# A change to a kernel

A Trainium2 kernel in Tile for eight cores. Each change is traced through the code before it is run; then its result is given, and at the end why.

## The inputs

The reference program's inputs, by name, type and shape, before any split over the cores:

~~~text
x: bfloat16 [4, 512, 64, 64]
L0_conv_wq: bfloat16 [128, 512]
L0_conv_bq: bfloat16 [128]
L0_conv_wk: bfloat16 [128, 512]
L0_conv_bk: bfloat16 [128]
L0_conv_wv: bfloat16 [128, 512]
L0_conv_bv: bfloat16 [128]
L0_conv_wo: bfloat16 [512, 128]
L0_conv_bo: bfloat16 [512]
L1_conv_W1: bfloat16 [128, 512]
L1_conv_s1: bfloat16 [128]
L1_conv_b1: bfloat16 [128]
L1_conv_Wr: bfloat16 [32, 128]
L1_conv_sr: bfloat16 [32]
L1_conv_br: bfloat16 [32]
L1_conv_Ws: bfloat16 [392, 32]
L1_conv_bs: bfloat16 [392]
L1_conv_W3: bfloat16 [512, 128]
L1_conv_s3: bfloat16 [512]
L1_conv_b3: bfloat16 [512]
~~~

## The kernel

This version passes the check below.

~~~python
import ml_dtypes
import numpy as np
import concourse.bass as bass
import concourse.tile as tile
from concourse import mybir
from concourse.libnrt import ArmIdentity, get_dma_mask_from_physical
BF = mybir.dt.bfloat16
F32 = mybir.dt.float32
ACT = mybir.ActivationFunctionType
ALU = mybir.AluOpType
ENG = mybir.EngineType
ALL = [list(range(8))]
PIECES = [[(0, 8)], [(29, 3), (8, 1)], [(25, 4), (9, 4)], [(13, 8)], [(21, 2)], [(23, 2)]]
SLOT = {}
for _p in PIECES:
    for _r0, _n in _p:
        for _r in range(_r0, _r0 + _n):
            SLOT[_r] = len(SLOT)
IN_SBUF = (2, 3, 4, 5, 6)
def input_shard_spec():
    return {"x": (("core_a", "core_b"), None, None, None)}
def kernel(tc, ins, outs):
    nc = tc.nc
    out = outs[0]
    by_logical = {a.logical: a.pa for a in (ArmIdentity(k, n=128) for k in range(128))}
    gm = np.zeros((128, 2), np.float32)
    gm[:, 0] = (np.arange(128) % 32) < 16
    gm[:, 1] = 1 - gm[:, 0]
    hm = np.zeros((2, 128, 2), np.float32)
    hm[0, :, 1] = 1.0
    hm[1, :, 0] = 1.0
    ident_d = nc.inline_tensor(np.eye(128).astype(ml_dtypes.bfloat16), name="ident_d")
    gm_d = nc.inline_tensor(gm, name="gm_d")
    hm_d = nc.inline_tensor(hm, name="hm_d")
    ctxs = []
    def enter(c):
        ctxs.append(c)
        return c.__enter__()
    sb = enter(tc.sbuf_pool(name="sb", bufs=1))
    wk = enter(tc.sbuf_pool(name="wk", bufs=2))
    pS = enter(tc.tile_pool(name="pS", bufs=3, space=bass.MemoryType.PSUM))
    pA = enter(tc.tile_pool(name="pA", bufs=1, space=bass.MemoryType.PSUM))
    pM = enter(tc.tile_pool(name="pM", bufs=3, space=bass.MemoryType.PSUM))
    dr = enter(tc.tile_pool(name="dr", bufs=1, space=bass.MemoryType.DRAM))
    lands = [sb.tile([128, 7, 1024], BF, name=f"land{c}") if c in IN_SBUF
             else dr.tile([7, 128, 1024], BF, name=f"land{c}") for c in range(8)]
    def land(u, q):
        return lands[u][:, q, :] if u in IN_SBUF else lands[u][q]
    K = [sb.tile([128, 2048], BF, name=f"K{i}") for i in range(2)]
    Vx = [sb.tile([128, 16, 129], BF, name=f"Vx{i}") for i in range(2)]
    ysend = sb.tile([128, 2, 192], BF, name="ysend")
    yrecv = sb.tile([128, 2, 192], BF, name="yrecv")
    yrecv2 = sb.tile([128, 2, 192], BF, name="yrecv2")
    mine = sb.tile([1, 8], BF, name="mine")
    every = sb.tile([1, 8, 8], BF, name="every")
    lands2 = [dr.tile([7, 128, 1024], BF, name=f"again{c}") for c in range(8)]
    cc = enter(tc.collective(replica_groups=ALL, shared_outs=[l[:] for l in lands] + [K[1][:], Vx[1][:], yrecv[:], yrecv2[:], every[:]] + [l[:] for l in lands2], sems=40))
    SK, SV, SY, SF, SY2, SU2 = cc.sems[34:40]
    WAVES = (((1, 2, 4), 16 * 2 + 8), ((3, 5, 6), 16 + 8 * 2), ((7,), 8))
    ONE = ((tuple(range(1, 8)), 16 * 3 + 8 * 4),)
    HALVED = ()
    arrive = {}
    free = list(cc.sems[:34])
    for u_ in range(8):
        arrive[u_, None] = [(ranks, n, free.pop(0)) for ranks, n in (WAVES if u_ >= 2 and u_ < 7 else ONE)]
        if u_ in HALVED:
            first, *later = arrive[u_, None]
            arrive[u_, 0] = [first]
            arrive[u_, 1] = [(*first[:2], free.pop(0)), *((ranks, 2 * n, sm) for ranks, n, sm in later)]
    hs = nc.sync.partition_id() % 2
    xin = ins["x"][0].rearrange("(t p) h w -> p t (h w)", p=128)
    ident = sb.tile([128, 128], BF, name="ident")
    def load(name, shape, src, eng=None):
        t = sb.tile(shape, BF, name=name)
        (eng or nc.scalar).dma_start(t[:], src)
        return t
    x_sb = sb.tile([128, 4, 2048], BF, name="x_sb")
    def load_x(r0, n):
        nc.sync.dma_start(x_sb[:, :, r0 * 64:(r0 + n) * 64], xin[:, :, bass.ds(hs * 2048 + r0 * 64, n * 64)])
    wk_n = load("wk_n", [128, 512], ins["L0_conv_wk"][:, :])
    nc.scalar.dma_start(ident[:], ident_d[:, :])
    load_x(0, 8)
    wq_n = load("wq_n", [128, 512], ins["L0_conv_wq"][:, :])
    wv_n = load("wv_n", [128, 512], ins["L0_conv_wv"][:, :])
    for r0 in (24, 8, 16):
        load_x(r0, 8)
    def vec(name, n, key, eng=None):
        if n <= 128:
            return load(name, [n, 1], ins[key].rearrange("(p o) -> p o", o=1), eng or nc.gpsimd)
        return load(name, [128, n // 128], ins[key].rearrange("(t p) -> p t", p=128), eng or nc.gpsimd)
    bk = vec("bk", 128, "L0_conv_bk")
    bvb = load("bvb", [128, 128], ins["L0_conv_bv"].rearrange("(o d) -> o d", o=1).broadcast_to([128, 128]), nc.gpsimd)
    bq = vec("bq", 128, "L0_conv_bq")
    w1_n = load("w1_n", [128, 512], ins["L1_conv_W1"][:, :], nc.sync)
    wo_n = load("wo_n", [128, 4, 128], ins["L0_conv_wo"].rearrange("(t p) d -> p t d", p=128), nc.sync)
    w3_n = load("w3_n", [128, 4, 128], ins["L1_conv_W3"].rearrange("(t p) d -> p t d", p=128), nc.sync)
    wr_n = load("wr_n", [32, 128], ins["L1_conv_Wr"][:, :], nc.gpsimd)
    ws_n = sb.tile([98, 4, 97], BF, name="ws_n")
    nc.gpsimd.memset(ws_n[:], 0.0)
    for o in (0, 64):
        nc.gpsimd.dma_start(ws_n[:, :, o:o + 32], ins["L1_conv_Ws"].rearrange("(t p) d -> p t d", p=98))
        nc.gpsimd.dma_start(ws_n[:, :, o + 32:o + 33], ins["L1_conv_bs"].rearrange("(t p o) -> p t o", p=98, o=1))
    s1 = vec("s1", 128, "L1_conv_s1", nc.scalar)
    b1 = vec("b1", 128, "L1_conv_b1", nc.scalar)
    sr = vec("sr", 32, "L1_conv_sr", nc.scalar)
    brr = sb.tile([97, 1], BF, name="brr")
    nc.gpsimd.memset(brr[:], 1.0)
    for o in (0, 64):
        nc.scalar.dma_start(brr[o:o + 32, :], ins["L1_conv_br"].rearrange("(p o) -> p o", o=1))
    bo = vec("bo", 512, "L0_conv_bo", nc.sync)
    s3 = vec("s3", 512, "L1_conv_s3", nc.sync)
    b3 = vec("b3", 512, "L1_conv_b3", nc.sync)
    gmask = sb.tile([128, 2], F32, name="gmask")
    nc.sync.dma_start(gmask[:], gm_d[:, :])
    hmask = sb.tile([128, 2], F32, name="hmask")
    nc.sync.dma_start(hmask[:], hm_d[bass.ds(hs, 1), :, :].rearrange("o p f -> (o p) f"))
    def f32c(name, t):
        o = sb.tile(list(t.shape), F32, name=name)
        nc.gpsimd.tensor_copy(o[:], t[:])
        return o
    def transp4(name, src_aps, width):
        n = len(src_aps)
        ps = pM.tile([128, 4, 128], BF, name="m")
        o = sb.tile([128, n, src_aps[0].shape[0]], BF, name=name)
        for i, a in enumerate(src_aps):
            nc.tensor.transpose(ps[:width, i, :a.shape[0]], a, ident[:a.shape[0], :a.shape[0]])
        nc.vector.tensor_copy(o[:width], ps[:width, :n, :src_aps[0].shape[0]])
        return o
    bk32 = f32c("bk32", bk)
    bq32 = f32c("bq32", bq)
    nc.gpsimd.memset(Vx[0][:, :, 128:129], 1.0)
    Q = sb.tile([128, 2048], BF, name="Q")
    zr = sb.tile([128, 16, 1], F32, name="zr")
    ones = sb.tile([128, 8], BF, name="ones")
    nc.gpsimd.memset(ones[:], 1.0)
    def proj(dst, wT, px, bias):
        ps = pM.tile([128, 512], F32, name="m")
        for t in range(4):
            nc.tensor.matmul(ps[:], wT[:, t, :], x_sb[:, t, px:px + 512], start=(t == 0), stop=(t == 3))
        nc.scalar.activation(dst[:, px:px + 512], ps[:], ACT.Identity, bias=bias[:, 0:1])
    def qproj(r0):
        ps = pM.tile([128, 512], F32, name="m")
        for t in range(4):
            nc.tensor.matmul(ps[:], wqT[:, t, :], x_sb[:, t, r0 * 64:r0 * 64 + 512], start=(t == 0), stop=(t == 3))
        i = 0
        while i < 8:
            n = 1
            while i + n < 8 and SLOT[r0 + i + n] == SLOT[r0 + i] + n:
                n += 1
            d = SLOT[r0 + i] * 64
            nc.scalar.activation(Q[:, d:d + n * 64], ps[:, i * 64:(i + n) * 64], ACT.Identity, bias=bq32[:, 0:1])
            i += n
    def vproj(px):
        ps = pM.tile([128, 4, 128], F32, name="m")
        for i in range(4):
            for t in range(4):
                nc.tensor.matmul(ps[:, i, :], x_sb[:, t, px + i * 128:px + (i + 1) * 128], wvT[:, t, :],
                                 start=(t == 0), stop=(t == 3))
        bv4 = bvb[:].rearrange("p (o d) -> p o d", o=1).broadcast_to([128, 4, 128])
        nc.vector.tensor_tensor(Vx[0][:, px // 128:px // 128 + 4, 0:128], ps[:], bv4, ALU.add)
    def to_sibling(dst, src, sem, n=16):
        for arm in tc.SwitchCoreId([ENG.Pool], n=128):
            t = by_logical[arm.logical ^ 1]
            m = get_dma_mask_from_physical(arm.pa.phys, t.phys)
            assert bin(m).count("1") == n
            cc.remote_dma(dst, src, remote_sem=sem, pid=t.pnc, routing_id=t.rid, dma_engine_mask=m)
        cc.wait_inc(sem, n, acquire=[dst])
    ms = tc.manual_schedule(engines={ENG.PE})
    ms.__enter__()
    zeros = sb.tile([128, 512], BF, name="zeros")
    nc.vector.memset(zeros[:], 0.0)
    def warm(n, w=512):
        ps = pS.tile([128, 512], F32, name="S")
        for _ in range(n):
            nc.tensor.matmul(ps[:, :w], zeros[:, 0:128], zeros[:, :w], start=True, stop=True)
    warm(8)
    transposed = {}
    for nm, w in (("wkT", wk_n), ("wqT", wq_n), ("wvT", wv_n)):
        transposed[nm] = transp4(nm, [w[:, i * 128:(i + 1) * 128] for i in range(4)], 128)
    wkT, wqT, wvT = transposed["wkT"], transposed["wqT"], transposed["wvT"]
    warm(3)
    proj(K[0], wkT, 0, bk32)
    qproj(0)
    proj(K[0], wkT, 24 * 64, bk32)
    vproj(0)
    proj(K[0], wkT, 8 * 64, bk32)
    vproj(24 * 64)
    proj(K[0], wkT, 16 * 64, bk32)
    to_sibling(K[1][:], K[0][:], SK)
    vproj(8 * 64)
    vproj(16 * 64)
    to_sibling(Vx[1][:], Vx[0][:], SV)
    w = {}
    w1s = sb.tile([128, 512], BF, name="w1s")
    w3s = sb.tile([128, 4, 128], BF, name="w3s")
    wrs = sb.tile([32, 128], BF, name="wrs")
    wrT = sb.tile([128, 97], BF, name="wrT")
    wowT = sb.tile([128, 128], BF, name="wowT")
    bias1 = sb.tile([128, 1], F32, name="bias1")
    bias_o = sb.tile([128, 4], F32, name="bias_o")
    wsp = sb.tile([97, 4, 192], BF, name="wsp")
    nc.gpsimd.memset(wrT[:], 0.0)
    nc.gpsimd.memset(wsp[:], 0.0)
    s1f, b1f, srf, s3f = (f32c(n, t) for n, t in (("s1f", s1), ("b1f", b1), ("srf", sr), ("s3f", s3)))
    brf = f32c("brf", brr)
    nc.vector.tensor_scalar(w1s[:], w1_n[:], s1f[:, 0:1], None, ALU.mult)
    for i in range(4):
        nc.vector.tensor_scalar(w3s[:, i, :], w3_n[:, i, :], s3f[:, i:i + 1], None, ALU.mult)
    nc.vector.tensor_scalar(wrs[:], wr_n[:], srf[:, 0:1], None, ALU.mult)
    nc.vector.tensor_tensor(bias_o[:], bo[:], b3[:], ALU.add)
    def w_a():
        w["w1sT"] = transp4("w1sT", [w1s[:, i * 128:(i + 1) * 128] for i in range(4)], 128)
    def w_b():
        w["woT"] = transp4("woT", [wo_n[:, i, :] for i in range(4)], 128)
    def w_c():
        w["w3sT"] = transp4("w3sT", [w3s[:, i, :] for i in range(4)], 128)
    def w_d():
        ps = pM.tile([128, 128], BF, name="m")
        nc.tensor.transpose(ps[:, 0:32], wrs[:], ident[:32, :32])
        for o in (0, 64):
            nc.vector.tensor_copy(wrT[:, o:o + 32], ps[:, 0:32])
    def w_e():
        ps = pM.tile([128, 512], F32, name="m")
        for t in range(4):
            nc.tensor.matmul(ps[:, 0:128], wo_n[:, t, :], w["w1sT"][:, t, :], start=(t == 0), stop=(t == 3))
        nc.vector.tensor_copy(wowT[:], ps[:, 0:128])
    def w_f():
        ps = pM.tile([128, 512], F32, name="m")
        for t in range(4):
            nc.tensor.matmul(ps[:, 0:1], w["w1sT"][:, t, :], bo[:, t:t + 1], start=(t == 0), stop=(t == 3))
        nc.vector.tensor_tensor(bias1[:], ps[:, 0:1], b1f[:], ALU.add)
    def w_g():
        ps = pM.tile([128, 4, 128], BF, name="m")
        for i in range(4):
            nc.tensor.transpose(ps[:97, i, :98], ws_n[:, i, :], ident[:98, :98])
        for g in range(8):
            p0 = 64 * (g // 4)
            nc.vector.tensor_copy(
                wsp[p0:p0 + 33, g % 4, 23:135].rearrange("p (i j) -> p i j", j=16)[:, :, 0:7],
                ps[p0:p0 + 33, g // 2, (g % 2) * 49:(g % 2) * 49 + 49].rearrange("p (i j) -> p i j", i=7))
    def w_q(r0):
        return lambda: qproj(r0)
    WEIGHTS = [w_q(24), w_q(8), w_a, w_b, w_e, w_f, w_c, w_q(16), w_d, w_g]
    ypad = sb.tile([128, 38, 72], BF, name="ypad")
    nc.gpsimd.memset(ypad[:], 0.0)
    Y2 = sb.tile([128, 8, 38, 16], BF, name="Y2")
    O = sb.tile([128, 2048], BF, name="O")
    LAG = 3
    pend = []
    norm = {}
    def steps(pi):
        runs = PIECES[pi]
        n = sum(nr for _, nr in runs) * 64
        q = Q[:, SLOT[runs[0][0]] * 64:SLOT[runs[0][0]] * 64 + n]
        nq = n // 128
        per = 512 // n
        accs = []
        def step(k0):
            S = pS.tile([128, per, n], F32, name="S")
            kb = K[k0 // 16]
            for k in range(per):
                kk = (k0 + k) % 16
                nc.tensor.matmul(S[:, k, :], kb[:, kk * 128:(kk + 1) * 128], q, start=True, stop=True)
            P = wk.tile([128, per, n], BF, name="P", bufs=5)
            nc.scalar.activation(P[:], S[:], ACT.Exp)
            def av():
                if k0 == 0:
                    accs.extend(pA.tile([128, 2, 256], F32, name=f"acc{i}") for i in range((nq + 1) // 2))
                for k in range(per):
                    kt = k0 + k
                    for i in range(nq):
                        nc.tensor.matmul(accs[i // 2][:, i % 2, 0:129], P[:, k, i * 128:(i + 1) * 128], Vx[kt // 16][:, kt % 16, :],
                                         start=(kt == 0 and i % 2 == 0), stop=(kt == 31), skip_group_check=True)
                if k0 + per == 32:
                    ons = []
                    for h in range((nq + 1) // 2):
                        m = min(2, nq - 2 * h)
                        i0 = SLOT[runs[0][0]] // 2 + 2 * h
                        rz = zr[:, i0:i0 + m, :]
                        nc.vector.reciprocal(rz, accs[h][:, :m, 128:129])
                        for i in range(m):
                            on = wk.tile([128, 128], BF, name="on", bufs=8)
                            if h:
                                nc.scalar.activation(on[:], accs[h][:, i, 0:128], ACT.Copy, scale=zr[:, i0 + i, :])
                            else:
                                nc.vector.tensor_scalar(on[:], accs[h][:, i, 0:128], zr[:, i0 + i, :], None, ALU.mult)
                            ons.append(on)
                    norm[pi] = ons
            pend.append(av)
            if len(pend) > LAG:
                pend.pop(0)()
        return [lambda k0=k0: step(k0) for k0 in range(0, 32, per)]
    def drain():
        while pend:
            pend.pop(0)()
    def o_q(pi):
        def f():
            ps = pM.tile([128, 512], BF, name="m")
            for i, on in enumerate(norm[pi]):
                nc.tensor.transpose(ps[:, i * 128:(i + 1) * 128], on[:], ident[:])
            o = 0
            for r0, nr in PIECES[pi]:
                nc.vector.tensor_copy(O[:, r0 * 64:(r0 + nr) * 64], ps[:, o * 64:(o + nr) * 64])
                o += nr
        return f
    def spread(p0, p1):
        for o in range(2):
            src = ypad[:, p0:p1, 8 * o:8 * o + 64].rearrange("p r (t w) -> p t r w", w=16)
            dst = Y2[:, :, p0:p1, :].rearrange("p (t o) r w -> p o t r w", o=2)[:, o]
            nc.vector.tensor_copy(dst, src)
    def y_q(r0, nr, after=None):
        px, n = r0 * 64, nr * 64
        st = {}
        def f0():
            st["ps"] = ps = pM.tile([128, 512], F32, name="m")
            for t in range(4):
                nc.tensor.matmul(ps[:, :n], w["w1sT"][:, t, :], x_sb[:, t, px:px + n], start=(t == 0), stop=False)
        def f1():
            ps = st["ps"]
            nc.tensor.matmul(ps[:, :n], wowT[:], O[:, px:px + n], start=False, stop=True)
            nc.vector.tensor_scalar(ypad[:, 3 + r0:3 + r0 + nr, 3:67], ps[:, :n].rearrange("p (r w) -> p r w", w=64),
                                    bias1[:, 0:1], 0.0, ALU.add, ALU.max)
            spread(3 + r0, 3 + r0 + nr)
            if after:
                after()
        return [f0, f1]
    bands = {}
    band_tiles = {}
    def band_q(parts, tail=False):
        nt = sum(nr for _, nr in parts) * 4
        if parts[0] not in band_tiles:
            band_tiles[parts[0]] = (sb.tile([97, 16, nt], BF, name=f"tt{parts[0][0]}"),
                                    sb.tile([128, 8, 16, nt], BF, name=f"band{parts[0][0]}"))
        tt, band = band_tiles[parts[0]]
        t0 = 0
        res = []
        for r0, nr in parts:
            def f(r0=r0, nr=nr, t0=t0):
                nb = nr // 2
                n = nr * 64
                ps = pM.tile([128, 512], F32, name="m")
                nc.tensor.matmul(ps[:97, :n], wrT[:], ypad[:, 3 + r0:3 + r0 + nr, 3:67], start=True, stop=True)
                for ra in range(2):
                    src = ps[:97, :n].rearrange("p (b a t w) -> p a b t w", b=nb, a=2, t=8)[:, ra]
                    dst = tt[:, ra * 8:(ra + 1) * 8, t0:t0 + nb * 8].rearrange("p w (b t) -> p b t w", b=nb)
                    nc.vector.tensor_scalar(dst, src, brf[:, 0:1], 0.0, ALU.add, ALU.max)
            res.append(f)
            for b in range(nr // 2):
                bands[r0 // 2 + b] = (band, t0 + b * 8)
            t0 += nr * 4
        na = 16 if nt <= 32 else 8
        for p in range(4):
            for a0 in range(0, 16, na):
                def g(p=p, a0=a0):
                    shape = [128, na, nt]
                    if tail == 2 and p % 2:
                        pss = [pS.tile(shape, F32, name="S") for _ in range(2)]
                    else:
                        pss = [pM.tile(shape, F32, name="m"),
                               pA.tile(shape, F32, name="acc1") if tail else pM.tile(shape, F32, name="m")]
                    for a in range(na):
                        s = 23 - ((a0 + a) // 8) * 16 - (a0 + a) % 8
                        for qd in range(2):
                            nc.tensor.matmul(pss[qd][:, a, :], wsp[64 * qd:64 * qd + 33, p, s:s + 128],
                                             tt[64 * qd:64 * qd + 33, a0 + a, :], start=True, stop=True, tile_position=(64 * qd, 0))
                    nc.vector.tensor_copy(band[:, p, a0:a0 + na, :], pss[0][:])
                    nc.scalar.copy(band[:, 4 + p, a0:a0 + na, :], pss[1][:])
                res.append(g)
        return res
    def out_view(q, u):
        b, h = q // 2, q % 2
        return out[b].rearrange("(t p) (e r) w -> e p t (r w)", p=128, e=16)[h * 8 + u]
    def unit_q(u, tail=False, send_to=None):
        st = {}
        def window(r):
            rb = 2 * u + r
            pool, name = (pS, "S") if u == 5 and r == 0 else (pM, "m")
            ps = pool.tile([128, 8, 128], BF, name=name)
            for t in range(8):
                nc.tensor.transpose(ps[:, t, :], Y2[:, t, 2 * rb:2 * rb + 8, :].rearrange("p r w -> p (r w)"), ident[:])
            st[r] = yw = wk.tile([128, 8, 128], BF, name="yw", bufs=4)
            if tail and r:
                nc.scalar.copy(yw[:], ps[:])
            else:
                nc.vector.tensor_copy(yw[:], ps[:])
        def main(r):
            if r == 0:
                st["ps"] = pM.tile([128, 2, 256], F32, name="m")
            ps = st["ps"]
            band, t0 = bands[2 * u + r]
            for t in range(8):
                for j in range(4):
                    o = ps[32 * j:32 * j + 32, :, r * 128:(r + 1) * 128].rearrange(
                        "p g (a w) -> p g a w", a=2)[:, :, :, 8 * t:8 * t + 8]
                    nc.tensor.matmul(o, st[r][:, t, 32 * j:32 * j + 32],
                                     band[:, 2 * j:2 * j + 2, :, t0 + t].rearrange("p g a -> p (g a)"),
                                     start=True, stop=True, tile_position=(0, 32 * j))
            if r == 1:
                st["inv"] = inv = wk.tile([128, 256], BF, name="inv", bufs=3)
                tmp = wk.tile([128, 256], F32, name="tmp")
                if tail:
                    nc.scalar.activation(tmp[:], ps[:, 0, :], ACT.Copy, scale=gmask[:, 0:1])
                else:
                    nc.vector.tensor_scalar(tmp[:], ps[:, 0, :], gmask[:, 0:1], None, ALU.mult)
                nc.vector.scalar_tensor_tensor(inv[:], ps[:, 1, :], gmask[:, 1:2], tmp[:], ALU.mult, ALU.add)
        def attn_proj(oh):
            px = u * 256
            pool, name = ((pA, "acc0"), (pS, "S"))[oh] if tail and u < 6 else ((pM, "m"), (pS, "S"))[oh] if tail else (pM, "m")
            st[2 + oh] = ps = pool.tile([128, 2, 256], F32, name=name)
            for o in range(2):
                ob = 2 * oh + o
                nc.tensor.matmul(ps[:, o, :], w["woT"][:, ob, :], O[:, px:px + 256], start=(o == 0), stop=False,
                                 skip_group_check=True)
                if tail and not o:
                    nc.tensor.matmul(ps[:, o, :], ident[:], x_sb[:, ob, px:px + 256], start=False, stop=False,
                                     skip_group_check=True)
        halved = tail and u in HALVED
        def inv_proj(oh):
            px = u * 256
            if halved:
                st["osb"] = osb = wk.tile([128, 2, 256], BF, name=f"osb{oh}", bufs=3)
            elif oh == 0:
                st["osb"] = osb = wk.tile([128, 4, 256], BF, name="osb", bufs=3)
            else:
                osb = st["osb"]
            ps = st[2 + oh]
            for o in range(2):
                ob = 2 * oh + o
                nc.tensor.matmul(ps[:, o, :], w["w3sT"][:, ob, :], st["inv"][:], start=False, stop=True, skip_group_check=True)
            for o in range(2):
                ob = 2 * oh + o
                dst = osb[:, o if halved else ob, :]
                if tail and not o:
                    nc.scalar.activation(dst, ps[:, o, :], ACT.Identity, bias=bias_o[:, ob:ob + 1])
                else:
                    nc.vector.scalar_tensor_tensor(dst, ps[:, o, :], bias_o[:, ob:ob + 1], x_sb[:, ob, px:px + 256],
                                                   ALU.add, ALU.add)
            if halved:
                send(osb, oh)
            elif oh == 1:
                (send_to or send)(osb)
        def send(osb, half=None):
            c = slice(0, 4) if half is None else slice(2 * half, 2 * half + 2)
            for arm in tc.SwitchCoreId([ENG.Pool, ENG.SP], n=128):
                r = arm.logical % 8
                if r == 0:
                    nc.sync.dma_start(out=out_view(0, u)[:, c, :], in_=osb[:])
                    for qs, n, sem in arrive[u, half]:
                        d = c if 1 in qs else slice(0, 4)
                        cc.wait_inc(sem, n, acquire=[land(u, q - 1)[:, d.start * 256:d.stop * 256] for q in qs])
                        for q in qs:
                            nc.sync.dma_start(out=out_view(q, u)[:, d, :],
                                              in_=land(u, q - 1).rearrange("p (t n) -> p t n", t=4)[:, d, :])
                else:
                    t = by_logical[arm.logical - r]
                    m = get_dma_mask_from_physical(arm.pa.phys, t.phys)
                    sem = next(sm for ranks, _, sm in arrive[u, half] + arrive[u, None] if r in ranks)
                    cc.remote_dma(land(u, r - 1)[:, c.start * 256:c.stop * 256], osb[:], remote_sem=sem, pid=t.pnc,
                                  routing_id=t.rid, dma_engine_mask=m)
        def both(f):
            def g():
                f(0)
                f(1)
            return g
        if tail:
            fin = [both(attn_proj), both(inv_proj)]
        else:
            fin = [lambda: (attn_proj(0), inv_proj(0)), lambda: (attn_proj(1), inv_proj(1))]
        return [lambda: window(0), lambda: window(1), lambda: main(0), lambda: main(1), *fin]
    def send_top():
        nc.vector.tensor_copy(ysend[:, 0, :].rearrange("p (r w) -> p r w", w=64), ypad[:, 3:6, 3:67])
    def send_bottom():
        nc.vector.tensor_copy(ysend[:, 1, :].rearrange("p (r w) -> p r w", w=64), ypad[:, 32:35, 3:67])
        to_sibling(yrecv[:], ysend[:], SY)
    def halo(yrecv=yrecv):
        for i, p0 in ((1, 0), (0, 35)):
            nc.vector.tensor_scalar(ypad[:, p0:p0 + 3, 3:67], yrecv[:, i, :].rearrange("p (r w) -> p r w", w=64),
                                    hmask[:, 1 - i:2 - i], None, ALU.mult)
            spread(p0, p0 + 3)
    def keep():
        warm(1)
    def weave(pi, pre, fill):
        att = steps(pi)
        done = 0
        lead = LAG if pi else 0
        for i, a in enumerate(att):
            if pi and i == LAG:
                for f in pre:
                    f()
            a()
            want = len(fill) * (i + 1 - lead) // max(1, len(att) - lead) if i >= lead else 0
            while done < want:
                fill[done]()
                done += 1
    def send_halo():
        nc.vector.tensor_copy(ysend[:, 0, :].rearrange("p (r w) -> p r w", w=64), ypad[:, 3:6, 3:67])
        nc.vector.tensor_copy(ysend[:, 1, :].rearrange("p (r w) -> p r w", w=64), ypad[:, 32:35, 3:67])
        to_sibling(yrecv[:], ysend[:], SY)
    y = {r0: y_q(r0, n, send_halo if r0 == 29 else None)
         for r0, n in ((0, 8), (29, 3), (8, 1), (25, 4), (9, 4), (13, 8), (21, 2), (23, 2))}
    b0 = band_q([(0, 8), (26, 6), (8, 2)])
    b2 = band_q([(10, 8), (18, 2)], True)
    b4 = band_q([(20, 6)], 2)
    U = {u: unit_q(u, u >= 4) for u in range(8)}
    def none():
        pass
    weave(0, [], WEIGHTS[:6])
    weave(1, WEIGHTS[6:], [y[0][0], o_q(0), y[0][1]])
    weave(2, [y[29][0], y[8][0]], [none, none, o_q(1), none, y[29][1], y[8][1], b0[0], none, none, none, none, none, none, none, halo, none])
    weave(3, [y[25][0], y[9][0]],
          [o_q(2), none, y[25][1], y[9][1], U[0][0], *b0[1:4], U[0][1], *b0[4:], *U[0][2:], *U[7], *U[1][:4]])
    ms.__exit__(None, None, None)
    ms = tc.manual_schedule(engines={ENG.PE, ENG.Activation, ENG.DVE})
    ms.__enter__()
    weave(4, [*U[1][4:], y[13][0]],
          [o_q(3), keep, y[13][1], keep, b2[0], b2[1], keep, *b2[2:], *U[2]])
    weave(5, [*U[3][:2], y[21][0]],
          [o_q(4), U[3][2], y[21][1], U[3][3], U[4][0], U[3][4], U[4][1], U[3][5], U[4][2], U[4][3]])
    drain()
    okb = sb.tile([128, 1], BF, name="okb")
    def check_rows():
        ok = wk.tile([128, 16], F32, name="ok")
        z = zr[:].rearrange("p a o -> p (a o)")
        nc.vector.tensor_scalar(ok[:], z, 1e-30, None, ALU.is_gt)
        nc.vector.scalar_tensor_tensor(ok[:], z, 1e20, ok[:], ALU.is_lt, ALU.mult)
        with nc.allow_low_precision("0 or 1"):
            nc.vector.tensor_reduce(okb[:], ok[:], mybir.AxisListType.X, ALU.min)
    def check():
        ps = pM.tile([128, 512], F32, name="m")
        nc.tensor.matmul(ps[:1, 0:8], okb[:], ones[:], start=True, stop=True)
        nc.vector.tensor_scalar(mine[:], ps[:1, 0:8], 127.5, None, ALU.is_lt)
        cc.remote_dma_broadcast_einops(every[:], mine[:], remote_sem=SF, repeat="R p f -> S p R f")
    tailq = [y[23][0], U[4][4], o_q(5), keep, U[4][5], y[23][1], keep, keep, b4[0], U[5][0], keep, b4[1], b4[2], U[5][4],
             b4[3], U[5][1], b4[4], check_rows, U[5][2], U[6][0], U[5][3], U[6][1], U[5][5], U[6][2], U[6][3], U[6][4],
             keep, check, U[6][5]]
    for f in tailq:
        f()
    ms.__exit__(None, None, None)
    any_bad = wk.tile([1, 1], F32, name="any_bad")
    bad_i = wk.tile([1, 1], mybir.dt.int32, name="bad_i")
    cc.wait_inc(SF, 16, acquire=[every[:]])
    nc.vector.tensor_reduce(any_bad[:], every[:].rearrange("p r f -> p (r f)"), mybir.AxisListType.X, ALU.max)
    nc.vector.tensor_copy(bad_i[:], any_bad[:])
    bad = nc.values_load(bad_i[0:1, 0:1], engines=(ENG.PE, ENG.Activation, ENG.DVE, ENG.Pool), min_val=0, max_val=1)
    row_of = {v: k for k, v in SLOT.items()}
    def attention_max(i):
        q = Q[:, i * 128:(i + 1) * 128]
        mx = wk.tile([128, 8], F32, name="mx")
        nm = wk.tile([128, 1], F32, name="nm")
        def scores(c):
            S = pS.tile([128, 512], F32, name="S")
            nc.tensor.matmul(S[:], q, K[c // 4][:, (c % 4) * 512:(c % 4) * 512 + 512], start=True, stop=True)
            return S
        for c in range(8):
            S = scores(c)
            nc.vector.tensor_reduce(mx[:, c:c + 1], S[:], mybir.AxisListType.X, ALU.max)
        nc.vector.tensor_reduce(nm[:], mx[:], mybir.AxisListType.X, ALU.max)
        nc.vector.tensor_scalar(nm[:], nm[:], -1.0, None, ALU.mult)
        acc = pA.tile([128, 2, 256], F32, name="acc0")
        for c in range(8):
            S = scores(c)
            P = wk.tile([128, 512], BF, name="P", bufs=5)
            nc.scalar.activation(P[:], S[:], ACT.Exp, bias=nm[:, 0:1])
            pt = pM.tile([128, 4, 128], BF, name="m")
            for k in range(4):
                nc.tensor.transpose(pt[:, k, :], P[:, k * 128:(k + 1) * 128], ident[:])
            PT = wk.tile([128, 4, 128], BF, name="P", bufs=5)
            nc.vector.tensor_copy(PT[:], pt[:])
            for k in range(4):
                kt = 4 * c + k
                nc.tensor.matmul(acc[:, 0, 0:129], PT[:, k, :], Vx[kt // 16][:, kt % 16, :], start=(kt == 0), stop=(kt == 31))
        nc.vector.reciprocal(zr[:, i, :], acc[:, 0, 128:129])
        on = wk.tile([128, 128], BF, name="on", bufs=8)
        nc.vector.tensor_scalar(on[:], acc[:, 0, 0:128], zr[:, i, :], None, ALU.mult)
        po = pM.tile([128, 128], BF, name="m")
        nc.tensor.transpose(po[:], on[:], ident[:])
        for k in range(2):
            r = row_of[2 * i + k]
            nc.vector.tensor_copy(O[:, r * 64:r * 64 + 64], po[:, k * 64:k * 64 + 64])
    with tc.If(bad != 0, preferred_fallthrough_block=False):
        for i in range(16):
            attention_max(i)
        for r0 in range(0, 32, 8):
            for f in y_q(r0, 8):
                f()
        nc.vector.tensor_copy(ysend[:, 0, :].rearrange("p (r w) -> p r w", w=64), ypad[:, 3:6, 3:67])
        nc.vector.tensor_copy(ysend[:, 1, :].rearrange("p (r w) -> p r w", w=64), ypad[:, 32:35, 3:67])
        to_sibling(yrecv2[:], ysend[:], SY2)
        halo(yrecv2)
        for parts in ([(0, 8), (26, 6), (8, 2)], [(10, 8), (18, 2)], [(20, 6)]):
            for f in band_q(parts):
                f()
        for u in range(8):
            def send2(osb, u=u):
                for arm in tc.SwitchCoreId([ENG.Pool], n=128):
                    r = arm.logical % 8
                    if r == 0:
                        nc.gpsimd.dma_start(out=out_view(0, u), in_=osb[:])
                    else:
                        t = by_logical[arm.logical - r]
                        m = get_dma_mask_from_physical(arm.pa.phys, t.phys)
                        cc.remote_dma(lands2[u][r - 1], osb[:], remote_sem=SU2, pid=t.pnc, routing_id=t.rid, dma_engine_mask=m)
            for f in unit_q(u, False, send2):
                f()
        for arm in tc.SwitchCoreId([ENG.Pool], n=128):
            if arm.logical % 8 == 0:
                cc.wait_inc(SU2, 8 * (16 * 3 + 8 * 4), acquire=[l[:] for l in lands2])
                for u in range(8):
                    for q in range(1, 8):
                        nc.gpsimd.dma_start(out=out_view(q, u), in_=lands2[u][q - 1].rearrange("p (t n) -> p t n", t=4))
    for c in reversed(ctxs):
        c.__exit__(None, None, None)
~~~

## The check

Each version is built for the chip and then run in the instruction-level simulator with its race detector on. The run must end, and the outputs must be finite and agree with the reference within bounds. A version can fail by a data race, a semaphore race, a deadlock, NaN or inf, wrong values, a read of memory that it has not written, or a refusal by the build. The simulator fills memory that was never written with NaN and refuses most reads of bytes that still belong to an earlier tile. Tile gives a tile its slot at its first write; tiles of one tag take their slots in the order in which the code first writes them, while other ready work may be reordered; a deadlock over slots is found when the kernel is built.

## Change 1, to the kernel above

~~~diff
--- before.py
+++ after.py
@@ -508,14 +508,15 @@
     weave(1, WEIGHTS[6:], [y[0][0], o_q(0), y[0][1]])
     weave(2, [y[29][0], y[8][0]], [none, none, o_q(1), none, y[29][1], y[8][1], b0[0], none, none, none, none, none, none, none, halo, none])
     weave(3, [y[25][0], y[9][0]],
-          [o_q(2), none, y[25][1], y[9][1], U[0][0], *b0[1:4], U[0][1], *b0[4:], *U[0][2:], *U[7], *U[1][:4]])
+          [o_q(2), none, y[25][1], y[9][1], U[0][0], *b0[1:4], U[0][1], *b0[4:], *U[0][2:], *U[7], *U[1][:3]])
     ms.__exit__(None, None, None)
     ms = tc.manual_schedule(engines={ENG.PE, ENG.Activation, ENG.DVE})
     ms.__enter__()
-    weave(4, [*U[1][4:], y[13][0]],
-          [o_q(3), keep, y[13][1], keep, b2[0], b2[1], keep, *b2[2:], *U[2]])
-    weave(5, [*U[3][:2], y[21][0]],
-          [o_q(4), U[3][2], y[21][1], U[3][3], U[4][0], U[3][4], U[4][1], U[3][5], U[4][2], U[4][3]])
+    weave(4, [U[1][3], U[2][0], y[13][0]],
+          [o_q(3), none, U[1][4], U[2][2], y[13][1], none, U[1][5], none, b2[0], b2[1], U[2][1], b2[2], none, b2[3], U[3][0], b2[4], none, b2[5],
+           U[3][1], b2[6], none, b2[7], keep, b2[8], U[4][0], b2[9], U[2][3], U[2][4]])
+    weave(5, [U[2][5], y[21][0], U[3][2], U[3][3]],
+          [o_q(4), none, U[3][4], y[21][1], U[3][5], none, U[4][2], U[4][1], none, U[4][3]])
     drain()
     okb = sb.tile([128, 1], BF, name="okb")
     def check_rows():
@@ -530,8 +531,8 @@
         nc.tensor.matmul(ps[:1, 0:8], okb[:], ones[:], start=True, stop=True)
         nc.vector.tensor_scalar(mine[:], ps[:1, 0:8], 127.5, None, ALU.is_lt)
         cc.remote_dma_broadcast_einops(every[:], mine[:], remote_sem=SF, repeat="R p f -> S p R f")
-    tailq = [y[23][0], U[4][4], o_q(5), keep, U[4][5], y[23][1], keep, keep, b4[0], U[5][0], keep, b4[1], b4[2], U[5][4],
-             b4[3], U[5][1], b4[4], check_rows, U[5][2], U[6][0], U[5][3], U[6][1], U[5][5], U[6][2], U[6][3], U[6][4],
+    tailq = [y[23][0], U[4][4], o_q(5), keep, y[23][1], U[4][5], keep, b4[0], U[5][0], keep, b4[1], b4[2], U[5][4],
+             b4[3], U[5][1], b4[4], keep, check_rows, U[5][2], U[6][0], U[5][3], U[6][1], U[5][5], U[6][2], U[6][3], U[6][4],
              keep, check, U[6][5]]
     for f in tailq:
         f()
~~~

### Trace

1. The hunks, in the diff's order.
   - Weave 3 ends with `*U[1][:3]` instead of `[:4]`, so `main(1)` of unit 1 moves into the next manual region. It touches tag `m` (PSUM, 3 slots), `yw`, `inv` and `tmp`.
   - Weave 4: `pre` becomes U1[3], U2[0], y13[0]. The fill becomes 28 entries that interleave U1[4:6], U2[1..4], the ten `b2` entries, U3[0], U3[1] and U4[0]. It touches `m`, `acc1`, `yw` (4 slots), `osb` and `inv`.
   - Weave 5: `pre` becomes U2[5], y21[0], U3[2], U3[3]. The fill becomes 10 entries, with U4[2] before U4[1].
   - `tailq`: y23[1] now precedes U4[5], one `keep` is gone before `b4[0]`, and one is added after `b4[4]`. It touches `m`, `S` and `acc0`.

2. Is every closure still called exactly once? `b2` has nt = 40, so na = 8, giving two `f` and eight `g`, indices 0 to 9. The fill lists 0 through 9 each once. U1: 0,1,2 | 3,4,5. U2: 0,2,1,3,4 | 5. U3: 0,1 | 2,3,4,5. U4: 0 | 2,1,3 | 4,5. U5 is 0,4,1,2,3,5 and U6 is 0 to 5. Nothing is lost or doubled.

3. Do the fill loops run to the end? Weave 4 has 8 steps and lead 3. `want = 28*(i+1-3)//5` gives 5, 11, 16, 22, 28 for i = 3..7. Weave 5 gives 2, 4, 6, 8, 10. All entries run. `o_q(3)` and `o_q(4)` come after steps 0, 1, 2 have popped the three pending `av`, and the last of those sets `norm[pi]`, so both lookups succeed.

4. Does each window read rows of Y2 already spread? Window rb reads padded rows 2rb..2rb+7, that is y rows 2rb-3..2rb+4.
   - U2[0], rb 4: rows 5..12, from y0, y8 and y9, finished in weave 3. It can precede y13.
   - U2[1], rb 5: rows 7..14; y13[1] is fill entry 5 and U2[1] is entry 11.
   - U3[0]: rows 9..16. U3[1]: rows 11..18. U4[0]: rows 13..20. All follow y13[1], which covers 13..20.
   - U4[1], rb 9: rows 15..22; it needs y21[1], which is entry 4 of weave 5 with U4[1] at entry 8.
   - U5[0], rb 10: rows 17..24; y23[1] precedes it in `tailq`.
   No unwritten Y2 bytes are read.

5. Does each `main` find its band? `b0` gives bands 0..4 and 13..15, `b2` gives 5..8 and 9, `b4` gives 10..12. U2[2] uses band 4, complete from weave 3, so it may run before `b2`. U2[3] uses band 5 and follows `b2[9]`. U3 uses 6 and 7, U4 uses 8 and 9, all in weave 5. U5[2] uses band 10 and stands after `b4[4]`. `b2[0]` reads rows 10..17 after y13[1]. `b4[0]` reads rows 20..25 after y23[1]. These close.

6. U4[2] runs before U4[1]. `main(0)` reads only `st[0]` and creates `st["ps"]`; `window(1)` sets `st[1]` before U4[3]. The same holds for U2[2] before U2[1].

7. Could `yw` (4 slots) run out? Entering weave 4: U1r1 live, 1. U1[3] frees it; U2[0] makes 1; U2[2] frees it; U2[1] 1; U3[0] 2; U3[1] 3; U4[0] 4. U2[3] frees to 3, U3[2] and U3[3] to 1, U4[2] to 0, U4[1] 1. The peak is exactly 4, and the next allocation comes only after frees. It closes without spare room.

8. Could `m` (3 slots) deadlock? U1's `st["ps"]` stays open over the region boundary and U1[3], the first `pre` entry, reads it out before any later `m` is written. Then U2[0] is short, y13 holds one. o_q(3) and U1[4] each use one more briefly. U2[2] opens another, so two are held; y13[1] allocates nothing and frees one.
   From there U2's tile is held from entry 4 to entry 27. U1[5], `b2[0]`, `b2[1]`, U2[1], each `b2` `g` (one `m` plus `acc1`), U3[0], U3[1] and U4[0] each need one `m`, read out at once by DVE or ACT. Two slots serve them. U2[3] then closes the long one.
   Suspicion: strictly cyclic slots would make the third of these wait on U2's tile, whose release needs later PE work. Tile's allocation takes a slot from a free pool, so any released slot serves. The suspicion closes on that.

9. Weave 5 on `m`: U2[5] brief, y21 held, U3[2] to U3[3] second, o_q(4) and U3[4] a second briefly, y21[1] frees. U4[2] held, U4[1] second, U4[3] frees. The peak is 2.

10. Tag `acc1` in weave 4: piece 3's `acc1` is last read in its final `av`, popped by step 2, before any `b2`. Piece 4 has nq = 1 and uses only `acc0`. Then U4[4] takes `acc0` after `drain()`. This closes.

11. `tailq` and tag `S` (3 slots). U4[4] holds `acc0` and one `S` until U4[5]; one `keep` lies between and needs a second. y23[1] before U4[5] reads O rows 23, 24 from o_q(5), already run. U5[4] holds one `S` until U5[5]; `b4[4]` takes two more. The new `keep` then needs an `S`: the two from `b4[4]` are freed by band copies earlier in DVE and ACT order. It again needs a non-cyclic slot, which the free pool gives. No engine waits on a later instruction of its own.

12. `inv` (3 slots): U1 until U1[5], U2 until U2[5], U3 from U3[3] to U3[5], U4 from U4[3] to U4[5]; at most two live. `osb` (3): U2's tile spans U2[4] to U2[5] with no other unit's tile opened between; it closes. O rows for U2 are 8..11 and for U3 12..15, both transposed earlier.

13. Are PSUM bits or banks disturbed by leaving `main` open? U2[2] writes columns 0:128 of each half in a private bank; U2[3] writes the others with `start=True`. The Trainium skill states (PSUM) that the first-matmul flag clears bits and not data. The earlier results survive, and nothing there accumulates. y13's open group also sits alone in its bank, so its accumulation survives U2[2].

14. Semaphores: sends are still emitted in the order U0, U7, U1, U2, U3, U4, U5, U6, and `arrive[u, None]` gives each unit its own. The SP waits on core 0 keep their order, and no increment or count changes.

15. Weighing: the data dependences all hold, and the only tight places are slots. The riskiest new hold is U2's `m` tile over most of weave 4, closed by U2[3] reading it out while two other slots rotate; next is the `S` for the new `keep`. The forecast is a pass, with a slot deadlock as the remaining risk.

Verdict before the run: it passes the check (chance of passing: 77 in 100).

### Result

The version passed the check.

## Why change 1 passed

A near version read memory that it had not written, or went out of bounds:

~~~text
concourse.bass_interp.WorkerFailure: Worker process crashed during simulation: 1 (exit code 1), 2 (exit code 1), 3 (exit code 1), 5 (exit code 1), 6 (exit code 1), 7 (exit code 1), 8 (exit code 1)
Worker 1 raised RuntimeError: Attempt to read data for sbuf tensor band10_637 (id: 70) accessed memory that's partially uninitialized
(The other workers' errors are in this exception's `raised`, and on stderr.)
~~~

From that version to this one:

~~~diff
--- before.py
+++ after.py
@@ -509,13 +509,13 @@
     weave(2, [y[29][0], y[8][0]], [none, none, o_q(1), none, y[29][1], y[8][1], b0[0], none, none, none, none, none, none, none, halo, none])
     weave(3, [y[25][0], y[9][0]],
-          [o_q(2), none, y[25][1], y[9][1], U[0][0], *b0[1:4], U[0][1], *b0[4:], *U[0][2:], *U[7], *U[1][:4]])
+          [o_q(2), none, y[25][1], y[9][1], U[0][0], *b0[1:4], U[0][1], *b0[4:], *U[0][2:], *U[7], *U[1][:3]])
     ms.__exit__(None, None, None)
     ms = tc.manual_schedule(engines={ENG.PE, ENG.Activation, ENG.DVE})
     ms.__enter__()
-    weave(4, [*U[1][4:], y[13][0]],
-          [o_q(3), U[2][0], keep, y[13][1], U[2][2], keep, b2[0], b2[1], U[2][1], b2[2], b2[3], U[2][3], keep, b2[4], U[2][4], b2[5],
-           U[2][5], keep, b2[6], U[3][0], b2[7], U[3][1], b2[8], keep, b2[9]])
-    weave(5, [keep, U[3][2], U[3][3], y[21][0]],
-          [o_q(4), U[4][0], U[3][4], y[21][1], U[3][5], none, U[4][2], U[4][1], none, U[4][3]])
+    weave(4, [U[1][3], U[2][0], y[13][0]],
+          [o_q(3), none, U[1][4], U[2][2], y[13][1], none, U[1][5], none, b2[0], b2[1], U[2][1], b2[2], none, b2[3], U[3][0], b2[4], none, b2[5],
+           U[3][1], b2[6], none, b2[7], keep, b2[8], U[4][0], b2[9], U[2][3], U[2][4]])
+    weave(5, [U[2][5], y[21][0], U[3][2], U[3][3]],
+          [o_q(4), none, U[3][4], y[21][1], U[3][5], none, U[4][2], U[4][1], none, U[4][3]])
     drain()
     okb = sb.tile([128, 1], BF, name="okb")
~~~

The easiest break is a read of a band before all of it is written. `unit_q(2)` at r = 1 uses `bands[5]`, filed by `band_q([(10, 8), (18, 2)], True)`. That tile is `band10`.

It has nt = 40, so na = 8, and its eight `g` steps are `b2[2]` to `b2[9]`. Each writes `band[:, p, a0:a0 + na, :]` and `band[:, 4 + p, a0:a0 + na, :]`. `main(1)` reads `band[:, 2 * j:2 * j + 2, :, t0 + t]` for j = 0 to 3, hence all eight groups.

The near version put `U[2][3]` directly after `b2[3]`. By then only p = 0 existed, groups 0 and 4, and already j = 0 wants group 1. Its message, a read of `band10_637` "partially uninitialized", fits that read. The reader is not named, but `U[2][3]` is the only step of the near version that reads this tile before `b2[9]`: U3 and U4 read it in weave 5.

The passing line, `b2[9], U[2][3], U[2][4]`, puts the read after the last write. `U[2][2]` may stay early because it uses band 4, from `b0`. U3 and U4 read bands 6 to 9 only in weave 5.

The rule comes from the code and the message: a consumer must be issued after every write of what it reads.

The price is that U2's `m` tile is held from `U[2][2]` to `U[2][3]`. The build and run completed with the other two slots.

The trace in hindsight. The forecast was right. Step 5 decided it: "U2[3] uses band 5 and follows `b2[9]`", the exact order the near version broke. The last step nevertheless ranked U2's long `m` hold and the `S` of the new `keep` as riskiest.

Recounts agree: 28 fill entries giving 5, 11, 16, 22, 28; a `yw` peak of 4; in code order at most two `m` tiles open at once in weave 4 and in weave 5.

Steps 8 and 11 rested on the free-pool account of slot allocation. The result settles that no slot deadlock arises here; the simulator pass settles nothing about the chip.

To carry over. When a change interleaves consumer steps with the steps that fill a shared tile, list which slices each step writes and place the consumer after the last one it reads. Then recount the slots of every tile that the delay keeps open.
